# A change to a kernel

A Trainium2 kernel in raw Bass. Each change is traced through the code before it is run; then its result is given, and at the end why.

## The inputs

From the reference program:

~~~python
kernel_name = 'mk_xattn_ffn_d1_seqx_r8_a23d23'
~~~

The reference program's inputs, by name, type and shape:

~~~text
x: float32 [32, 64, 128]
ctx_1024: float32 [32, 64, 128]
fside_BxSx3_0: float32 [32, 64, 3]
L0_xattn_Wq: float32 [128, 128]
L0_xattn_bq: float32 [128]
L0_xattn_Wk: float32 [128, 128]
L0_xattn_bk: float32 [128]
L0_xattn_Wv: float32 [128, 128]
L0_xattn_bv: float32 [128]
L0_xattn_Wo: float32 [128, 128]
L0_xattn_bo: float32 [128]
L0_xattn_dist_emb: float32 [33, 16]
L0_ffn_gate_wi: float32 [128, 512]
L0_ffn_gate_bi: float32 [512]
L0_ffn_gate_wo: float32 [512, 128]
L0_ffn_gate_bo: float32 [128]
L0_ffn_exp_wi: float32 [8, 128, 512]
L0_ffn_exp_bi: float32 [8, 512]
L0_ffn_exp_wo: float32 [8, 512, 128]
L0_ffn_exp_bo: float32 [8, 128]
~~~

## The kernel

This version passes the check below. Parts that the changes do not touch are left out, as marked.

~~~python
from contextlib import ExitStack
import numpy as np
import concourse.bass as bass
from concourse import mybir
F32 = mybir.dt.float32
BF16 = mybir.dt.bfloat16
I32 = mybir.dt.int32
U32 = mybir.dt.uint32
ALU = mybir.AluOpType
ACT = mybir.ActivationFunctionType
AX = mybir.AxisListType
P = 128
# ... lines 13 to 17 left out
CAND = 32
CAP = 128
PRODUCTS = [(0, 0), (0, 1), (0, 2), (1, 0), (1, 1), (2, 0)]
def build(nc, x, ctx_in, pos, Wq, bq, Wk, bk, Wv, bv, Wo, bo, emb, g_wi, g_bi, g_wo, g_bo, e_wi, e_bi, e_wo, e_bo, out):
    B, L, D = x.shape
# ... lines 23 to 25 left out
    T = B * L // P
    F = g_wi.shape[1]
    FC = F // P
    E = e_wi.shape[0]
    NG = 4
    TG = T // NG
# ... lines 32 to 43 left out
    NC = T * CAND // P
    XWW = 3 * D + 4 * E
# ... lines 46 to 48 left out
    with st:
# ... lines 50 to 53 left out
        def sem(name):
# ... lines 55 to 70 left out
        gbo_b = sb("gbo_b", [P, D], F32)
# ... lines 72 to 78 left out
        XW = sb("XW", [P, T, XWW], BF16)
# ... lines 80 to 126 left out
        G1 = sb("G1", [P, T, P], BF16)
        GT1 = sb("GT1", [P, T, P], BF16)
        XC = sb("XC", [P, NC, XWW], BF16)
        OC = sb("OC", [P, NC, D], F32)
        OCr = sb("OCr", [P, NC, D], F32)
        OC3 = sb("OC3", [P, 3, NC, D], BF16)
        G2 = sb("G2", [P, NC, SLOTS], BF16)
# ... lines 134 to 137 left out
        LG = sb("LG", [P, TG, D], F32)
        v8 = sb("v8", [P, T, 8], F32)
        i8 = sb("i8", [P, T, 8], U32)
        i2f = sb("i2f", [P, T, 2], F32)
        vs = sb("vs", [P, T], F32)
        w2 = sb("w2", [P, T, 2], F32)
        eq = sb("eq", [P, 2, T, E], F32)
        we = sb("we", [P, 2, T, E], F32)
        Wt = sb("Wt", [P, T, E], F32)
        Wr = sb("Wr", [P, T, E], F32)
# ... lines 148 to 151 left out
        slot = sb("slot", [P, NC, E], F32)
        GT2 = sb("GT2", [P, NC, E, P], BF16)
        XG = sb("XG", [P, SLOTS], F32)
        he = sb("he", [P, 2, FC, CAP], F32)
        hr = sb("hr", [P, 2, FC, CAP], F32)
        SE = sb("SE", [P, E, FC, CAP], F32)
        eb_exp = sb("eb_exp", [P, E, FC], F32)
        eb_lin = sb("eb_lin", [P, E, FC], F32)
        memc = sb("memc", [P, NC, E], BF16)
        wsl = sb("wsl", [P, E], F32)
        Yr = sb("Yr", [P, 2, 2, D], F32)
        Y3 = sb("Y3", [P, 3, E, D], BF16)
        pair = [st.enter_context(nc.psum_tensor(f"pair{i}", [P, 1024], F32)) for i in range(4)]
        bank = [pair[i // 2][:, 512 * (i % 2):512 * (i % 2) + 512] for i in range(8)]
        SPS = [bank[0], bank[1], bank[2], bank[3]]
        PTP = [bank[4], bank[5]]
# ... lines 168 to 173 stand in the diff
            "pool_const", "d_out", "var_done", "rstd_done", "d_small", "xn_done", "xb_done"))
        var2_done, rstd2_done, d_watt, d_tab, ct_tr, k_mm, v_mm, ct_ev = map(sem, (
            "var2_done", "rstd2_done", "d_watt", "d_tab", "ct_tr", "k_mm", "v_mm", "ct_ev"))
        k_hi, v_ev, xt_tr, q_mm, xt_ev, q_hi, bcol_ready, df_done = map(sem, (
            "k_hi", "v_ev", "xt_tr", "q_mm", "xt_ev", "q_hi", "bcol_ready", "df_done"))
        f_done, sq_done, d2_clamped, sqrt_done, near_done, edge_done, ge_done, d_gate = map(sem, (
            "f_done", "sq_done", "d2_clamped", "sqrt_done", "near_done", "edge_done", "ge_done", "d_gate"))
        d_ew, ao_tr, wo_mm, aot_ev, sub_done, exp_done, pv_mm, p_tr = map(sem, (
            "d_ew", "ao_tr", "wo_mm", "aot_ev", "sub_done", "exp_done", "pv_mm", "p_tr"))
        pt_ev, n2_tr, n2_ev, consts2, h_mm, sg_done, cnt_done, xc_mm = map(sem, (
            "pt_ev", "n2_tr", "n2_ev", "consts2", "h_mm", "sg_done", "cnt_done", "xc_mm"))
        xc_ev, g1_tr, xg_mm, xg_ev, g2_tr, gt2_ev, eh_mm = map(sem, (
            "xc_ev", "g1_tr", "xg_mm", "xg_ev", "g2_tr", "gt2_ev", "eh_mm"))
        se_done, he_done, dve_c, bd_zero, wq_scaled, k_r, q_r, bd_ready = map(sem, (
            "se_done", "he_done", "dve_c", "bd_zero", "wq_scaled", "k_r", "q_r", "bd_ready"))
        x2_done, mv2_done, n2_done, ao_done, lg_mm, lg_ev, rank_mm, cnt_half = map(sem, (
            "x2_done", "mv2_done", "n2_done", "ao_done", "lg_mm", "lg_ev", "rank_mm", "cnt_half"))
        dve_outer, g1_done, slot_mm, dve_inner, g2_done, ws_mm = map(sem, (
            "dve_outer", "g1_done", "slot_mm", "dve_inner", "g2_done", "ws_mm"))
        wsl_done, hr_done, y_mm, yb_done, y3_done, sc_mm, oc3_done = map(sem, (
# ... lines 194 to 201 stand in the diff
        d_cx = [sem(f"d_cx{g}") for g in range(NG)]
        d_x = [sem(f"d_x{g}") for g in range(NG)]
        x_back = [sem(f"x_back{q}") for q in range(NC)]
        d_bb = [sem(f"d_bb{i}") for i in range(4)]
        d_part = {s: [sem(f"d_{s}part{i}") for i in range(2)] for s in "qk"}
        d_stack = {s: [sem(f"d_{s}stack{i}") for i in range(2)] for s in "qk"}
        STORES = 3
        STACKS = {"k": 2, "q": 1}
        def chain(eng, s, first=0):
            n = [0]
            def link(ins):
                n[0] += 1
                ins.then_inc(s, 1)
                eng.wait_ge(s, first + n[0])
            return link, n
# ... lines 217 to 221 left out
        tiles = lambda g: slice(TG * g, TG * (g + 1))
        block = st.enter_context(nc.Block())
        @block.sync
        def _(sp):
            sp.dma_start(posq[:, :, :], pos.rearrange("b l c -> (b l) c").rearrange("(t p) c -> p t c", p=P)).then_inc(d_pos, 16)
            for b2 in range(2):
                src = pos.rearrange("(t b) k c -> b t (k c)", b=2)[b2:b2 + 1]
                sp.dma_start(posk[b2 * L:(b2 + 1) * L].rearrange("p t k c -> p t (k c)"),
                             src.broadcast_to([L, T, L * 3])).then_inc(d_pos, 16)
            for g in range(NG):
# ... lines 232 to 236 left out
            def spread_bins(t):
# ... lines 238 to 241 left out
                sp.dma_start(BB[:, t % 4, :], bins_dram[t].rearrange("j i b m -> j (i b m)").unsqueeze(1).broadcast_to([JB, NB, IB * P])
                             ).then_inc(d_bb[t % 4], 16)
            def store_parts(s, g):
                sp.wait_ge({"q": q_parts, "k": k_parts}[s], g + 1)
                now = slice(GTOK * g, GTOK * (g + 1))
                dst, src = part_dram[s][:, :, now], parts[s][:, g % 2]
                for first, last in ((0, 3), (3, 5), (5, 6)):
                    if s == "k":
                        take = src[:, 0:last - first, :]
                    else:
                        i = PRODUCTS[first][0]
                        take = src[:, i:i + 1, :].broadcast_to([P, last - first, GTOK])
                    sp.dma_start(dst[:, first:last, :], take).then_inc(d_part[s][g % 2], 16)
            def stack_parts(s, g):
# ... lines 256 to 258 left out
                now = slice(GTOK * g, GTOK * (g + 1))
# ... lines 260 to 281 left out
            for t in range(4, T):
# ... lines 283 to 289 left out
                if t == TG + 2:
# ... lines 291 to 293 left out
                    sp.dma_start(gbo_b[:, :], row(g_bo).broadcast_to([P, D])).then_inc(d_gate, 16)
# ... lines 295 to 302 left out
            for g in range(NG):
                sp.wait_ge(x_back[g], outer)
                sp.dma_start(out_dram[:, tiles(g), :], X[:, tiles(g), :]).then_inc(d_out, 16)
            sp.wait_ge(d_out, 16 * NG)
        @block.gpsimd
        def _(pool):
# ... lines 309 to 330 left out
            nc.gpsimd.tensor_tensor(rstd[:, :], vare[:, :], half_neg[:, :], ALU.pow).then_inc(rstd_done, 1)
            pool.wait_ge(rstd_done, 1)
            link(nc.gpsimd.memset(lower[:, :], 1.0))
            link(nc.gpsimd.affine_select(out=lower[:, :], in_=lower[:, :], compare_op=ALU.is_gt, fill=0.0,
                                         base=0, pattern=[[1, P]], channel_multiplier=-1))
            link(nc.gpsimd.memset(ones_bf[:, :], 1.0))
            link(nc.gpsimd.iota(slot_iota[:, :], [[1, CAP]], base=0, channel_multiplier=0, allow_small_or_imprecise_dtypes=True))
            link(nc.gpsimd.iota(exp_iota[:, :], [[1, E]], base=0, channel_multiplier=0, allow_small_or_imprecise_dtypes=True))
            nc.gpsimd.tensor_copy(ident_bf[:, :], ident[:, :]).then_inc(pool_const, 1)
            pool.wait_ge(pool_const, 5)
            pool.wait_ge(d_bo, 16)
            pool.wait_ge(xn_done, NG)
            nc.gpsimd.tensor_tensor(X[:, :, :], X[:, :, :], bo_b[:, :].unsqueeze(1).broadcast_to([P, T, D]), ALU.add).then_inc(xb_done, 1)
            pool.wait_ge(xb_done, 1)
            for g in range(NG):
                pool.wait_ge(var2_done, g + 1)
# ... lines 347 to 352 stand in the diff
            act.dma_start(tab_last[:, :], emb[NB:NB + 1, :].broadcast_to([P, H])).then_inc(d_tab, 16)
            act.dma_start(base_f[:, 0].rearrange("p h c -> p (h c)"), emb[NB:NB + 1, :].broadcast_to([BR, H])).then_inc(d_tab, 16)
            for g in range(NG):
                act.dma_start(CX[:, tiles(g), :], cx_dram[:, tiles(g), :]).then_inc(d_cx[g], 16)
                if g == 0:
                    for i, w in ((1, Wk), (2, Wv)):
                        act.dma_start(w_att[:, i, :], w).then_inc(d_watt, 16)
                    for i, v in enumerate((bq, bk, bv)):
                        act.dma_start(bcols[:, i:i + 1], col(v)).then_inc(d_small, 16)
            for i, w in ((0, Wq), (3, Wo)):
                act.dma_start(w_att[:, i, :], w).then_inc(d_watt2, 16)
            act.dma_start(bo_b[:, :], row(bo).broadcast_to([P, D])).then_inc(d_bo, 16)
            def base_values(a, c):
                nc.scalar.activation(QS[PR_ROWS:KR, a, c:c + 2, :], base_m[:, c:c + 2].unsqueeze(2).broadcast_to([BR, 2, GTOK]),
                                     ACT.Copy).then_inc(base_rows, 1)
            def evac_ct(g):
# ... lines 369 to 372 left out
                nc.scalar.activation(CT[:, g % 2, :].rearrange("p (b i j) -> p b i j", b=BG, j=JB),
                                     PTP[g % 2][:, :].rearrange("p (b j i) -> p b i j", b=BG, j=JB), ACT.Copy).then_inc(ct_ev, 1)
            def k_first(g):
# ... lines 376 to 378 left out
                nc.scalar.activation(parts["k"][:, g % 2, 0, :], bank[g][:, :], ACT.Identity, bias=bcols[:, 1:2]).then_inc(k_hi, 1)
            def values(g):
                act.wait_ge(v_mm, g + 1)
                for h2 in range(2):
                    q = slice(h2 * L, (h2 + 1) * L)
                    nc.scalar.activation(VD[q, BG * g:BG * (g + 1), :, h2 * HD:(h2 + 1) * HD],
                                         (OPS, MPS)[g % 2][q, :].rearrange("p (b c d) -> p b c d", b=BG, c=HP), ACT.Copy).then_inc(v_ev, 1)
# ... lines 386 to 398 left out
            def evac_xt(g):
# ... lines 400 to 402 left out
                nc.scalar.activation(XT[:, g % 2, :], PTP[g % 2][:, :], ACT.Copy).then_inc(xt_ev, 1)
            def q_first(g):
# ... lines 405 to 407 left out
                nc.scalar.activation(parts["q"][:, g % 2, 0, :], bank[g][:, :], ACT.Identity, bias=bcols[:, 3:4]).then_inc(q_hi, 1)
# ... lines 409 to 443 left out
            def aot(t):
# ... lines 445 to 447 left out
                nc.scalar.activation(AOT[:, t % 2, :], MPS[:, 0:P], ACT.Identity, bias=bcols[:, 2:3]).then_inc(aot_ev, 1)
            def first_part(g):
                act.wait_ge(n2_done, g + 1)
                nc.scalar.activation(XW[:, tiles(g), 0:D], XN2[:, tiles(g), :], ACT.Copy).then_inc(p0_done, 1)
            def second_part(g):
                act.wait_ge(x2r_done, g + 1)
                nc.scalar.activation(XW[:, tiles(g), D:2 * D], x2r[:, :, :], ACT.Copy).then_inc(p1_done, 1)
            def evac_n2(g):
# ... lines 456 to 458 left out
                nc.scalar.activation(XN2T[:, GTOK * g:GTOK * (g + 1)], PTP[g % 2][:, :], ACT.Copy).then_inc(n2_ev, 1)
            for t in range(T):
# ... lines 461 to 464 left out
                for half in range(2):
                    act.wait_ge(p_tr, 2 * t + half + 1)
                    nc.scalar.activation(PT[:, t % 2, 4 * half:4 * half + 4, :].rearrange("p c n -> p (c n)"),
                                         PTP[half][:, :], ACT.Copy).then_inc(pt_ev, 1)
# ... lines 469 to 481 left out
            for g in range(NG):
                for c in range(FC):
# ... lines 484 to 487 left out
                    nc.scalar.activation(GE[:, n % 2, :], SPS[n % 4][:, :], ACT.Exp, bias=gb_exp[:, c:c + 1])
                    nc.scalar.activation(GR[:, n % 2, :], SPS[n % 4][:, :], ACT.Relu, bias=gbi[:, c:c + 1]).then_inc(ge_done, 1)
                    if g == 0 and c == 1:
                        aot(T - 1)
                    if c == FC - 2 and g < NG - 1:
                        evac_n2(g + 1)
                if 1 <= g < NG - 1:
# ... lines 495 to 499 left out
            for i in range(2):
                nc.scalar.activation(w_eo[:, 4 * i:4 * i + 4], w_eo[:, 4 * i:4 * i + 4], ACT.Copy, scale=SELU_SCALE).then_inc(eo_scaled, 1)
            for i in range(2):
                act.wait_ge(eb_mm, i + 1)
                nc.scalar.activation(ebo_rows[0:1, 4 * i:4 * i + 4, :].rearrange("a e h -> a (e h)"), SPS[2 + i][0:1, :], ACT.Copy).then_inc(eb_row, 1)
# ... lines 505 to 508 left out
            with act.Fori(0, outer) as ro:
                for q in range(NC):
                    act.wait_ge(xc_mm, ro * NC + q + 1)
                    nc.scalar.activation(XC[:, q, :], bank[q][:, 0:XWW], ACT.Copy).then_inc(xc_ev, 1)
                for half in range(2):
                    act.wait_ge(g1_tr, ro * 2 + half + 1)
                    nc.scalar.activation(GT1[:, half * (T // 2):(half + 1) * (T // 2), :].rearrange("p t n -> p (t n)"),
                                         PTP[half][:, :].bitcast(BF16), ACT.Copy).then_inc(gt1_ev, 1)
                with act.Fori(ro * inner, ro * inner + inner) as k:
                    for i in range(2):
                        act.wait_ge(xg_mm, k * 2 + i + 1)
                        nc.scalar.activation(XG[:, i * 512:(i + 1) * 512], (OPS, MPS)[i][:, :], ACT.Copy).then_inc(xg_ev, 1)
                    def weigh(i):
# ... lines 522 to 527 left out
                        last.then_inc(y0_done, 1)
                    for e in range(E):
# ... lines 530 to 532 left out
                        h = bank[e % 4]
# ... lines 534 to 542 left out
        def _(dve):
# ... lines 544 to 547 left out
            nc.vector.tensor_tensor(df, posq[:, :, :].unsqueeze(2).broadcast_to([P, T, L, 3]), posk, ALU.subtract).then_inc(df_done, 1)
            for g in range(NG):
# ... lines 550 to 552 left out
                if g == 1:
                    dve.wait_ge(d_small, 48)
                    nc.vector.tensor_scalar(bcols[:, 3:4], bcols[:, 0:1], SC, None, ALU.mult).then_inc(bcol_ready, 1)
# ... lines 556 to 559 left out
            nc.vector.tensor_scalar(vare[:, :], mv[:, :, 1], EPS, None, ALU.add).then_inc(var_done, 1)
            dve.wait_ge(d_watt2, 32)
            nc.vector.tensor_scalar(w_q[:, :], w_att[:, 0, :], SC, None, ALU.mult).then_inc(wq_scaled, 1)
            dve.wait_ge(sq_done, 1)
            link(nc.vector.tensor_tensor(d2, df[:, :, :, 0], df[:, :, :, 1], ALU.add))
            link(nc.vector.tensor_tensor(d2, d2, df[:, :, :, 2], ALU.add))
            nc.vector.tensor_scalar(d2, d2, 1e-30, 1e30, ALU.max, ALU.min).then_inc(d2_clamped, 1)
            def split(s, g, first_step=False):
# ... lines 568 to 570 left out
                nc.vector.scalar_tensor_tensor(out=rest[:, :], in0=bank[g][:, :], scalar=bias, in1=p3[:, 0, :],
                                               op0=ALU.add, op1=ALU.subtract).then_inc(done_r, 1)
# ... lines 573 to 575 left out
            def split_end(s, g):
# ... lines 577 to 580 left out
                nc.vector.tensor_tensor(p3[:, 2, :], rest[:, :], p3[:, 1, :], ALU.subtract).then_inc(done, 1)
                dve.wait_ge(done, g + 1)
            def shifts(ts):
                return nc.vector.scalar_tensor_tensor(out=shift[:, ts], in0=mv[:, ts, 0], scalar=-1.0, in1=rstd[:, ts], op0=ALU.mult, op1=ALU.mult)
            dve.wait_ge(rstd_done, 1)
            shifts(slice(0, T)).then_inc(shift_done, 1)
# ... lines 587 to 589 left out
            link(nc.vector.tensor_scalar(dv, dv, NB / MAX_DIST, float(NB), ALU.mult, ALU.min))
            nc.vector.tensor_scalar(rt, dv, 2.0 ** 23, -2.0 ** 23, ALU.add, ALU.add).then_inc(near_done, 1)
            dve.wait_ge(d_tab, 48)
            link(nc.vector.tensor_tensor(tab[:, :], tab[:, :], tab_last[:, :], ALU.subtract))
            link(nc.vector.tensor_copy(tab_h[:, 0], tab[:, :]))
            link(nc.vector.tensor_tensor(tab_r[:, :], tab[:, :], tab_h[:, 0], ALU.subtract))
            link(nc.vector.tensor_copy(tab_h[:, 1], tab_r[:, :]))
            link(nc.vector.tensor_tensor(tab_h[:, 2], tab_r[:, :], tab_h[:, 1], ALU.subtract))
            dve.wait_ge(bd_zero, 1)
            for j in range(JB):
                q = slice(NB * j, NB * (j + 1))
# ... lines 601 to 603 left out
            nc.vector.tensor_tensor(binv[:, :, :], rt, dv, ALU.subtract).then_inc(bins_done, 1)
# ... lines 605 to 608 left out
            link(nc.vector.tensor_tensor(base_f[:, 1, 1, :], odd_even[:, :, 1], odd_even[:, :, 0], ALU.subtract))
            for s in range(3):
                link(nc.vector.tensor_copy(base_s[:, s], base_f[:, 1]))
                if s < 2:
                    link(nc.vector.tensor_tensor(base_f[:, 1], base_f[:, 1], base_s[:, s], ALU.subtract))
            dve.wait_ge(pool_const, 1)
            link(nc.vector.memset(base_m[:, :], 0.0))
            for r in range(BR):
                last = nc.vector.scalar_tensor_tensor(out=base_m[:, :], in0=base_s[:, r % 3, r // 3], scalar=ident[PR_ROWS:KR, PR_ROWS + r:PR_ROWS + r + 1],
                                                      in1=base_m[:, :], op0=ALU.mult, op1=ALU.add)
# ... lines 619 to 629 left out
            def parts2(g):
                dve.wait_ge(p0_done, g + 1)
                nc.vector.tensor_tensor(x2r[:, :, :], XN2[:, tiles(g), :], XW[:, tiles(g), 0:D], ALU.subtract).then_inc(x2r_done, 1)
            def parts2_end(g):
                dve.wait_ge(x2r_done, g + 1)
                dve.wait_ge(p1_done, g + 1)
                nc.vector.tensor_tensor(XW[:, tiles(g), 2 * D:3 * D], x2r[:, :, :], XW[:, tiles(g), D:2 * D], ALU.subtract).then_inc(p2_done, 1)
                dve.wait_ge(p2_done, g + 1)
            def after_attention(r, t):
                if r is not None:
                    dve.wait_ge(wo_mm, r + 1)
                    nc.vector.tensor_tensor(X[:, r, :], X[:, r, :], MPS[:, P:2 * P], ALU.add).then_inc(x2_done, 1)
                if t is not None:
                    dve.wait_ge(pv_mm, t + 1)
                    o = OPS[:, 0:HP * VW].rearrange("p (c w) -> p c w", w=VW)
                    nc.vector.reciprocal(rsum[:, :].rearrange("p (c h) -> p c h", h=2), o[:, :, 2 * HD:VW]).then_inc(rsum_done, 1)
# ... lines 646 to 648 left out
                if t is not None:
# ... lines 650 to 652 left out
                    nc.vector.tensor_tensor(AO[:, t % 2, :].rearrange("p (c h d) -> p c h d", c=HP, h=2),
                                            o[:, :, 0:2 * HD].rearrange("p c (h d) -> p c h d", h=2),
                                            rsum[:, :].rearrange("p (c h) -> p c h", h=2).unsqueeze(3).broadcast_to([P, HP, 2, HD]),
                                            ALU.mult).then_inc(ao_done, 1)
                if r is not None:
                    dve.wait_ge(stats_done, r + 1)
                    nc.vector.bn_aggr(mv[:, r, :], stats[:, r, :]).then_inc(mv2_done, 1)
                    if r % TG == TG - 1:
                        dve.wait_ge(mv2_done, r + 1)
                        g = r // TG
                        nc.vector.tensor_scalar(vare[:, tiles(g)], mv[:, tiles(g), 1], EPS, None, ALU.add).then_inc(var2_done, 1)
# ... lines 664 to 671 left out
            for t in range(T):
# ... lines 673 to 679 left out
                nc.vector.tensor_tensor(PR[:, t % 2].rearrange("p h (i k) -> p h i k", i=2), rows,
                                        mx[:, t % 2].unsqueeze(2).unsqueeze(3).broadcast_to([P, H, 2, L // 2]), ALU.subtract).then_inc(sub_done, 1)
                if t + 2 < T:
                    one_hot(t + 2)
                if t >= 1:
                    after_attention(t - 2 if t >= 2 else None, t - 1)
                if t == 0:
                    split_end("q", NG - 1)
                if t >= 6 and t % TG == 2:
                    shifts2(t // TG - 1)
                if 7 <= t < T - 1 and t % TG == 3:
                    parts2(t // TG - 1)
                if t >= 8 and t % TG == 0:
                    parts2_end(t // TG - 2)
                if t == 9:
                    dve.wait_ge(d_gate, 64)
                    nc.vector.tensor_scalar(w_go[:, :, :], w_go[:, :, :], SELU_SCALE, None, ALU.mult)
                    nc.vector.tensor_scalar(gb_exp[:, :], gbi[:, :], float(np.log(SELU_ALPHA)), None, ALU.add).then_inc(consts2, 1)
# ... lines 698 to 714 stand in the diff
                link(nc.vector.tensor_copy(i2f[:, ts, :], i8[:, ts, 0:2]))
                for k_ in range(2):
                    last = nc.vector.tensor_tensor(eq[:, k_, ts], i2f[:, ts, k_:k_ + 1].broadcast_to([P, T, E]), e_(exp_iota), ALU.is_equal)
                link(last)
# ... lines 719 to 729 stand in the diff
                    dve.wait_ge(ge_done, n + 1)
                    if c == 0 and g >= 2:
                        dve.wait_ge(lg_mm, g - 1)
                    nc.vector.scalar_tensor_tensor(out=SG[:, g % 2, c, :], in0=GE[:, n % 2, :], scalar=SELU_ALPHA,
# ... lines 734 to 739 stand in the diff
                    dve.wait_ge(gb_ready, 1)
                    shifts2(NG - 1)
                    parts2(NG - 2)
                    dve.wait_ge(d_ew, 16 * (2 * E + 2))
                    nc.vector.tensor_scalar(eb_lin[:, :, :], ebi[:, :, :], -SELU_ALPHA, None, ALU.add)
# ... lines 745 to 757 stand in the diff
            link(nc.vector.tensor_scalar(rank[:, :], Ub[:, :], -FAR, FAR, ALU.mult, ALU.add))
            dve.wait_ge(rank_mm, 1)
            link(nc.vector.tensor_tensor(rank[:, :], rank[:, :], MPS[:, T * E:T * E + T], ALU.add))
            nc.vector.reduce_max(cnt[:, 0:1], MPS[:, T * E + T:T * E + 2 * T], AX.X)
            link(nc.vector.reduce_sum(cnt[:, 2:], MPS[:, 0:T * E].rearrange("p (t e) -> p e t", e=E), AX.X))
            link(nc.vector.reduce_max(cnt[:, 1:2], cnt[:, 2:], AX.X))
            nc.vector.tensor_scalar(cnt[:, 0:1], cnt[:, 0:1], float(CAND - 1), float(CAND), ALU.add, ALU.max)
            link(nc.vector.tensor_scalar(cnt[:, 1:2], cnt[:, 1:2], float(CAP - 1), float(CAP), ALU.add, ALU.max))
            link(nc.vector.tensor_scalar(cnt[:, 1:2], cnt[:, 1:2], float(MAXRI * CAP), None, ALU.min))
# ... lines 767 to 778 stand in the diff
            inner = dve.value_load(cnt_i[0:1, 1:2], min_val=1, max_val=MAXRI)
            OSTEPS, ISTEPS = 10, 2
            dve.wait_ge(g1_zero, 1)
            with dve.Fori(0, outer) as ro:
                olink, on = chain(dve, dve_outer, ro * OSTEPS)
                for j in range(TG):
                    last = nc.vector.tensor_tensor(G1[:, j::TG, j * CAND:(j + 1) * CAND],
                                                   rank[:, j::TG].unsqueeze(2).broadcast_to([P, NC, CAND]),
                                                   slot_iota[:, 0:CAND].unsqueeze(1).broadcast_to([P, NC, CAND]), ALU.is_equal)
                last.then_inc(g1_done, 1)
                dve.wait_ge(g1_done, ro + 1)
                olink(nc.vector.tensor_scalar(rank[:, :], rank[:, :], -float(CAND), None, ALU.add))
                olink(nc.vector.memset(OC[:, :, :], 0.0))
                dve.wait_ge(mem_mm, ro + 1)
                nc.vector.tensor_copy(memc[:, :, :], OPS[:, 0:NC * E].rearrange("p (q e) -> p q e", e=E)).then_inc(mem_ev, 1)
                dve.wait_ge(mem_ev, ro + 1)
                olink(nc.vector.tensor_scalar(slot[:, :, :], memc[:, :, :], -FAR, FAR, ALU.mult, ALU.add))
                dve.wait_ge(slot_mm, ro + 1)
                olink(nc.vector.tensor_tensor(slot[:, :, :], slot[:, :, :], MPS[:, 0:NC * E].rearrange("p (q e) -> p q e", e=E), ALU.add))
                with dve.Fori(ro * inner, ro * inner + inner) as k:
                    ilink, inn = chain(dve, dve_inner, k * ISTEPS)
                    for q in range(NC):
                        last = nc.vector.tensor_tensor(G2[:, q, :].rearrange("p (e s) -> p e s", e=E),
                                                       slot[:, q, :].unsqueeze(2).broadcast_to([P, E, CAP]),
                                                       slot_iota[:, :].unsqueeze(1).broadcast_to([P, E, CAP]), ALU.is_equal)
                        last.then_inc(g2_done, 1)
                    dve.wait_ge(g2_done, k * NC + NC)
                    ilink(nc.vector.tensor_scalar(slot[:, :, :], slot[:, :, :], -float(CAP), None, ALU.add))
                    def evac_gt2(q):
                        dve.wait_ge(g2_tr, k * NC + q + 1)
                        nc.vector.tensor_copy(GT2[:, q].rearrange("p e n -> p (e n)"), PTP[q % 2][:, :].bitcast(BF16)).then_inc(gt2_ev, 1)
                    def selu(e):
                        dve.wait_ge(he_done, k * E + e + 1)
                        for c in range(FC // 2, FC):
                            last = nc.vector.tensor_scalar(hr[:, e % 2, c, :], bank[e % 4][:, c * CAP:(c + 1) * CAP],
                                                           eb_lin[:, e, c:c + 1], -SELU_ALPHA, ALU.add, ALU.max)
                        last.then_inc(hr_done, 1)
                        dve.wait_ge(hr_done, k * E + e + 1)
                        nc.vector.scalar_tensor_tensor(out=SE[:, e], in0=he[:, e % 2], scalar=SELU_ALPHA, in1=hr[:, e % 2],
                                                       op0=ALU.min, op1=ALU.add).then_inc(se_done, 1)
                    def weigh_rest(i):
                        dve.wait_ge(y0_done, k * NY + i + 1)
                        for j in range(2):
                            e = 2 * i + j
                            last = nc.vector.scalar_tensor_tensor(out=Yr[:, i % 2, j], in0=YB[i][:, j * D:(j + 1) * D], scalar=wsl[:, e:e + 1],
                                                                  in1=Y3[:, 0, e, :], op0=ALU.mult, op1=ALU.subtract)
                        last.then_inc(yr_done, 1)
                        dve.wait_ge(yr_done, k * NY + i + 1)
                        es = slice(2 * i, 2 * i + 2)
                        nc.vector.tensor_copy(Y3[:, 1, es], Yr[:, i % 2]).then_inc(yb_done, 1)
                        dve.wait_ge(yb_done, k * NY + i + 1)
                        nc.vector.tensor_tensor(Y3[:, 2, es], Yr[:, i % 2], Y3[:, 1, es], ALU.subtract).then_inc(y3_done, 1)
# ... lines 831 to 833 left out
                    nc.vector.reduce_sum(wsl[:, :], OPS[:, 0:3 * E].rearrange("p (e s) -> p e s", s=3), AX.X).then_inc(wsl_done, 1)
# ... lines 835 to 844 left out
                    ilink(nc.vector.tensor_tensor(OC[:, :, :], OC[:, :, :], bank[4][:, :].rearrange("p (q h) -> p q h", q=NC), ALU.add))
                    assert inn[0] == ISTEPS, inn
                for i in range(2):
                    qs = slice(2 * i, 2 * i + 2)
                    olink(nc.vector.tensor_copy(OC3[:, 0, qs], OC[:, qs, :]))
                    olink(nc.vector.tensor_tensor(OCr[:, qs, :], OC[:, qs, :], OC3[:, 0, qs], ALU.subtract))
                    olink(nc.vector.tensor_copy(OC3[:, 1, qs], OCr[:, qs, :]))
                    nc.vector.tensor_tensor(OC3[:, 2, qs], OCr[:, qs, :], OC3[:, 1, qs], ALU.subtract).then_inc(oc3_done, 1)
                for q in range(NC):
                    dve.wait_ge(back_mm, ro * NC + q + 1)
                    nc.vector.tensor_tensor(X[:, tiles(q), :], X[:, tiles(q), :], bank[q][:, :].rearrange("p (t h) -> p t h", t=TG), ALU.add).then_inc(x_back[q], 1)
                for q in range(NC):
# ... lines 857 to 859 left out
        def _(pe):
            mm, tr = nc.tensor.matmul, nc.tensor.transpose
            def ctx_transposes(g):
# ... lines 863 to 865 left out
                for u in range(TG):
                    last = tr(PTP[g % 2][:, u * P:(u + 1) * P], CX[:, TG * g + u, :], ident[:, :])
                last.then_inc(ct_tr, 1)
            def project_kv(g):
                pe.wait_ge(ct_ev, g + 1)
                mm(bank[g][:, :], w_att[:, 1, :], CT[:, g % 2, :], start=True, stop=True).then_inc(k_mm, 1)
# ... lines 872 to 874 left out
                for b in range(BG):
                    for h2 in range(2):
                        last = mm((OPS, MPS)[g % 2][h2 * L:(h2 + 1) * L, b * L:(b + 1) * L],
# ... lines 878 to 883 left out
            for g in range(NG):
                project_kv(g)
                if g + 2 < NG:
                    ctx_transposes(g + 2)
            def x_transposes(g):
# ... lines 889 to 891 left out
                else:
                    pe.wait_ge(ct_ev, NG)
                for u in range(TG):
                    last = tr(PTP[g % 2][:, u * P:(u + 1) * P], XN[:, g % 2, u, :], ident[:, :])
                last.then_inc(xt_tr, 1)
            def project_q(g):
                pe.wait_ge(xt_ev, g + 1)
                pe.wait_ge(k_r, g + 1)
                mm(bank[g][:, :], w_q[:, :], XT[:, g % 2, :], start=True, stop=True).then_inc(q_mm, 1)
# ... lines 901 to 904 left out
            def biases(t):
# ... lines 906 to 913 left out
                for i in range(IB):
                    ih, i8_ = i // 8, i % 8
                    o = SPS[two + ih][:, :].rearrange("p (h i j) -> p i h j", h=H, i=8)[:, i8_]
                    for s in range(3):
                        mm(o, OH[:, t % 2, i * P:(i + 1) * P], BD[:, s], start=(i8_ == 0 and s == 0), stop=False, skip_group_check=True)
            def scores(t):
# ... lines 920 to 925 left out
                for b2 in range(2):
                    q0 = (t % TG) * P + b2 * L
                    for c in range(HP):
                        for ih in range(2):
                            last = mm(SPS[two + ih][b2 * L:(b2 + 1) * L, c * L:(c + 1) * L],
# ... lines 931 to 934 left out
            def p_transposes(t):
                pe.wait_ge(exp_done, t + 1)
                for half in range(2):
                    if t >= 1:
                        pe.wait_ge(pt_ev, 2 * (t - 1) + half + 1)
                    else:
                        pe.wait_ge(xt_ev, NG)
                    for c in range(4):
                        cc = 4 * half + c
                        last = tr(PTP[half][:, c * P:(c + 1) * P], PR[:, t % 2, 2 * cc:2 * cc + 2, :].rearrange("p h k -> p (h k)"), ident[:, :])
                    last.then_inc(p_tr, 1)
            def p_v(t):
                if t >= 1:
                    pe.wait_ge(ao_done, t)
                else:
                    pe.wait_ge(v_ev, 2 * NG)
                for c in range(HP):
                    if c % 4 == 0:
                        pe.wait_ge(pt_ev, 2 * t + c // 4 + 1)
                    for b2 in range(2):
                        last = mm(OPS[b2 * L:(b2 + 1) * L, c * VW:(c + 1) * VW], PT[:, t % 2, c, b2 * L:(b2 + 1) * L],
                                  VD[:, 2 * t + b2, c, :], start=True, stop=True)
                last.then_inc(pv_mm, 1)
            def ao_transpose(t):
# ... lines 959 to 961 left out
                tr(MPS[:, 0:P], AO[:, t % 2, :], ident[:, :]).then_inc(ao_tr, 1)
            def out_project(t):
                pe.wait_ge(aot_ev, t + 1)
                mm(MPS[:, P:2 * P], AOT[:, t % 2, :], w_att[:, 3, :], start=True, stop=True).then_inc(wo_mm, 1)
# ... lines 966 to 973 left out
            def n2_transposes(g):
# ... lines 975 to 979 left out
                for u in range(TG):
                    last = tr(PTP[g % 2][:, u * P:(u + 1) * P], XN2[:, TG * g + u, :], ident[:, :])
                last.then_inc(n2_tr, 1)
            def hidden(g, c):
# ... lines 984 to 992 left out
                mm(SPS[n % 4][:, :], w_gi[:, c * P:(c + 1) * P], XN2T[:, GTOK * g:GTOK * (g + 1)], start=True, stop=True).then_inc(h_mm, 1)
# ... lines 994 to 1008 left out
                    out_project(t - 1)
                if t + 2 < T:
                    scores(t + 2)
            def gate_correction():
                for c in range(FC):
                    last = mm(OPS[:, 0:D], neg_alpha[:, :], w_go[:, c, :], start=(c == 0), stop=(c == FC - 1))
                last.then_inc(gb_mm, 1)
            def expert_corrections():
                for i in range(2):
                    pe.wait_ge(eo_scaled, i + 1)
                    for c in range(FC // 2):
                        last = mm(SPS[2 + i][0:1, :], neg_alpha[:, 0:1], w_eo[:, 4 * i:4 * i + 4, c, :], start=(c == 0), stop=(c == FC // 2 - 1))
                    last.then_inc(eb_mm, 1)
            def logits(g):
                pe.wait_ge(sg_done, FC * (g + 1))
                if g >= 2:
# ... lines 1025 to 1037 stand in the diff
            n2_transposes(1)
            out_project(T - 1)
            pe.wait_ge(consts2, 1)
            gate_correction()
            for g in range(1, NG):
                for c in range(FC):
                    hidden(g, c)
                if g < NG - 1:
                    n2_transposes(g + 1)
# ... lines 1047 to 1057 stand in the diff
            inner = pe.value_load(cnt_i[0:1, 1:2], min_val=1, max_val=MAXRI)
            pe.wait_ge(eb_row, 2)
            with pe.Fori(0, outer) as ro:
                pe.wait_ge(g1_done, ro + 1)
                for q in range(NC):
                    for j in range(TG):
                        last = mm(OPS[:, q * E:(q + 1) * E], G1[:, TG * q + j, :], XW[:, TG * q + j, 3 * D + 3 * E:], start=(j == 0), stop=(j == TG - 1))
                last.then_inc(mem_mm, 1)
                def places():
                    pe.wait_ge(mem_ev, ro + 1)
                    for q in range(NC - 1):
                        mm(MPS[:, (q + 1) * E:NC * E].rearrange("p (q e) -> p q e", e=E), ones_bf[:, :],
# ... lines 1070 to 1086 stand in the diff
                        pe.wait_ge(xc_ev, ro * NC + q + 1)
                        for s in range(3):
                            for i in range(2):
                                last = mm((OPS, MPS)[i][:, :], XC[:, q, s * D:(s + 1) * D], G2[:, q, i * 512:(i + 1) * 512],
                                          start=(q == 0 and s == 0), stop=(q == NC - 1 and s == 2))
                                if q == NC - 1 and s == 2:
                                    last.then_inc(xg_mm, 1)
                    def g2_transposes(q):
                        if q >= 2:
                            pe.wait_ge(gt2_ev, k * NC + q - 1)
                        pb = PTP[q % 2][:, :].bitcast(BF16)
                        for e in range(E):
                            last = tr(pb[:, e * P:(e + 1) * P], G2[:, q, e * CAP:(e + 1) * CAP], ident_bf[:, :])
                        last.then_inc(g2_tr, 1)
                    def hidden(e):
                        if e >= 4:
                            pe.wait_ge(se_done, k * E + e - 3)
                        b = bank[e % 4]
                        for c in range(FC):
                            last = mm(b[:, c * CAP:(c + 1) * CAP], w_ei[:, e, c * P:(c + 1) * P], XG[:, e * CAP:(e + 1) * CAP],
                                      start=True, stop=True)
                        last.then_inc(eh_mm, 1)
                    def output(e):
# ... lines 1110 to 1113 left out
                        if e == 4:
                            pe.wait_ge(gt2_ev, k * NC + NC)
                        if e == E - 2:
                            pe.wait_ge(yr_done, k * NY + 1)
                        o = YB[i][:, j * D:(j + 1) * D]
                        mm(o, ones_row[:, :], ebo_rows[:, e, :], start=True, stop=False)
                        for c in range(FC):
                            last = mm(o, SE[:, e, c, :], w_eo[:, e, c, :], start=False, stop=(c == FC - 1))
                        if j == 1:
                            last.then_inc(y_mm, 1)
                    def scatter(i):
                        pe.wait_ge(y3_done, k * NY + i + 1)
                        for q in range(NC):
                            for e in range(2 * i, 2 * i + 2):
                                for s in range(3):
                                    last = mm(PTP[0][:, q * D:(q + 1) * D], GT2[:, q, e, :], Y3[:, s, e, :],
                                              start=(i == 0 and q == 0 and e == 0 and s == 0), stop=(e == E - 1 and s == 2), skip_group_check=True)
                        return last
                    pe.wait_ge(gt1_ev, ro * 2 + 2)
# ... lines 1133 to 1136 left out
                    for e in range(E):
                        for q in range(NC):
                            last = mm(OPS[:, 3 * e:3 * e + 3], G2[:, q, e * CAP:(e + 1) * CAP],
                                      XC[:, q, 3 * D + e:3 * D + 3 * E:E], start=(q == 0), stop=(q == NC - 1))
# ... lines 1141 to 1153 left out
                for q in range(NC):
                    if q % 2 == 0:
                        pe.wait_ge(oc3_done, ro * 2 + q // 2 + 1)
                    for j in range(TG):
                        for s in range(3):
                            last = mm(bank[q][:, j * D:(j + 1) * D], GT1[:, TG * q + j, :], OC3[:, s, q, :], start=(s == 0), stop=(s == 2))
# ... lines 1160 to 1178 left out
~~~

## The check

Each version is built for the chip and then run in the instruction-level simulator with its race detector on. The run must end, and the outputs must be finite and agree with the reference within bounds. A version can fail by a data race, a semaphore race, a deadlock, NaN or inf, wrong values, a read of memory that it has not written, or a refusal by the build. The simulator fills memory that was never written with NaN and refuses most reads of bytes that still belong to an earlier tile. The race detector takes semaphore waits and drains, with what follows from them, as order. Queue order serves between TensorE's matmuls and transposes, except in the row-tile case below; on another engine it does not order a compute instruction's write after an earlier compute instruction's read, whatever the distance. It also counts as data races, when nothing orders them, two engines on one PSUM bank and 32-partition quadrant, reads included; two matmuls from different row tiles of one tiling mode into one bank and quadrant; and two Pool instructions in which different Q7 cores both read or both write the same 16 partitions, the cores being counted from each operand's start partition. A wait on an engine's compute instruction covers its earlier compute instructions. Most reads of SBUF or PSUM bytes last written under another tensor's name are refused, padding included.

## Change 1, to the kernel above

~~~diff
--- before.py
+++ after.py
@@ -168,6 +168,7 @@
         OPS, MPS = bank[6], bank[7]
         YB = [OPS, MPS, PTP[1], OPS]
         NY = len(YB)
+        LGB = [PTP[0], PTP[1], MPS, SPS[0]]
         d_pos, bins_done, d_binw, oh_done, q_parts, k_parts, s_mm, pool_c = map(sem, (
             "d_pos", "bins_done", "d_binw", "oh_done", "q_parts", "k_parts", "s_mm", "pool_c"))
         pool_const, d_out, var_done, rstd_done, d_small, xn_done, xb_done = map(sem, (
@@ -194,8 +195,8 @@
             "wsl_done", "hr_done", "y_mm", "yb_done", "y3_done", "sc_mm", "oc3_done"))
         shift_done, p0_done, p1_done, p2_done, x2r_done, eb_mm, eb_row = map(sem, (
             "shift_done", "p0_done", "p1_done", "p2_done", "x2r_done", "eb_mm", "eb_row"))
-        mem_mm, mem_ev, y0_done, yr_done, gt1_ev, eo_scaled, g1_zero = map(sem, (
-            "mem_mm", "mem_ev", "y0_done", "yr_done", "gt1_ev", "eo_scaled", "g1_zero"))
+        mem_mm, mem_ev, y0_done, yr_done, gt1_ev, eo_scaled, g1_zero, vs_done, w3_done = map(sem, (
+            "mem_mm", "mem_ev", "y0_done", "yr_done", "gt1_ev", "eo_scaled", "g1_zero", "vs_done", "w3_done"))
         gb_mm, gb_ready, back_mm, d_watt2, d_bo, base_ready, base_rows = map(sem, (
             "gb_mm", "gb_ready", "back_mm", "d_watt2", "d_bo", "base_ready", "base_rows"))
         rsum_done, stats_done, vd_zero = map(sem, ("rsum_done", "stats_done", "vd_zero"))
@@ -347,6 +348,18 @@
                 nc.gpsimd.tensor_tensor(rstd[:, tiles(g)], vare[:, tiles(g)], half_neg[:, tiles(g)], ALU.pow).then_inc(rstd2_done, 1)
             pool.wait_ge(mv2_done, T)
             nc.gpsimd.memset(G1[:, :, :].rearrange("p t n -> p (t n)").bitcast(F32), 0.0).then_inc(g1_zero, 1)
+            pool.wait_ge(f_done, 1)
+            pool.wait_ge(vs_done, 1)
+            link(nc.gpsimd.tensor_tensor(w2[:, :, :], v8[:, :, 0:2], vs[:, :].unsqueeze(2).broadcast_to([P, T, 2]), ALU.mult))
+            for k_ in range(2):
+                last = nc.gpsimd.tensor_tensor(we[:, k_], eq[:, k_], w2[:, :, k_:k_ + 1].broadcast_to([P, T, E]), ALU.mult)
+            link(last)
+            link(nc.gpsimd.tensor_tensor(Wt[:, :, :], we[:, 0], we[:, 1], ALU.add))
+            w3 = [XW[:, :, 3 * D + s * E:3 * D + (s + 1) * E] for s in range(3)]
+            link(nc.gpsimd.tensor_copy(w3[0], Wt[:, :, :]))
+            link(nc.gpsimd.tensor_tensor(Wr[:, :, :], Wt[:, :, :], w3[0], ALU.subtract))
+            link(nc.gpsimd.tensor_copy(w3[1], Wr[:, :, :]))
+            nc.gpsimd.tensor_tensor(w3[2], Wr[:, :, :], w3[1], ALU.subtract).then_inc(w3_done, 1)
         @block.scalar
         def _(act):
             act.dma_start(tab[:, :], emb[0:NB, :].unsqueeze(0).broadcast_to([JB, NB, H])).then_inc(d_tab, 16)
@@ -698,17 +711,20 @@
             after_attention(None, T - 1)
             after_attention(T - 2, None)
             dve.wait_ge(pool_const, 5)
-            def top2(g):
-                dve.wait_ge(lg_mm, g + 1)
-                nc.vector.tensor_tensor(LG[:, :, :], (OPS, MPS)[g % 2][:, :].rearrange("p (t h) -> p t h", t=TG),
-                                        gbo_b[:, :].unsqueeze(1).broadcast_to([P, TG, D]), ALU.add).then_inc(lg_ev, 1)
-                dve.wait_ge(lg_ev, g + 1)
-                for u in range(TG):
+            def gate_logits(g, us, n, o):
+                dve.wait_ge(lg_mm, n)
+                nc.vector.tensor_tensor(LG[:, us, :], o[:, :].rearrange("p (t h) -> p t h", t=TG)[:, us, :],
+                                        gbo_b[:, :].unsqueeze(1).broadcast_to([P, us.stop - us.start, D]), ALU.add).then_inc(lg_ev, 1)
+                dve.wait_ge(lg_ev, n)
+            def maxima(g, us):
+                for u in range(us.start, us.stop):
                     last = nc.vector.max(v8[:, TG * g + u, :], LG[:, u, :])
                 link(last)
-                for u in range(TG):
+            def places_of_maxima(g, us):
+                for u in range(us.start, us.stop):
                     last = nc.vector.max_index(i8[:, TG * g + u, :], v8[:, TG * g + u, :], LG[:, u, :])
-                link(last)
+                return last
+            every = slice(0, TG)
             def choose():
                 ts = slice(0, T)
                 e_ = lambda a: a[:, :].unsqueeze(1).broadcast_to([P, T, E])
@@ -719,11 +735,7 @@
                 link(nc.vector.tensor_tensor(XW[:, ts, 3 * D + 3 * E:], eq[:, 0, ts], eq[:, 1, ts], ALU.add))
                 nc.vector.reduce_max(Ub[:, ts], XW[:, ts, 3 * D + 3 * E:], AX.X).then_inc(f_done, 1)
                 link(nc.vector.tensor_tensor(vs[:, ts], v8[:, ts, 0], v8[:, ts, 1], ALU.add))
-                link(nc.vector.reciprocal(vs[:, ts], vs[:, ts]))
-                link(nc.vector.tensor_tensor(w2[:, ts, :], v8[:, ts, 0:2], vs[:, ts].unsqueeze(2).broadcast_to([P, T, 2]), ALU.mult))
-                for k_ in range(2):
-                    last = nc.vector.tensor_tensor(we[:, k_, ts], eq[:, k_, ts], w2[:, ts, k_:k_ + 1].broadcast_to([P, T, E]), ALU.mult)
-                link(last)
+                nc.vector.reciprocal(vs[:, ts], vs[:, ts]).then_inc(vs_done, 1)
             for g in range(NG):
                 for c in range(FC):
                     n = FC * g + c
@@ -734,6 +746,12 @@
                                                    in1=GR[:, n % 2, :], op0=ALU.min, op1=ALU.add).then_inc(sg_done, 1)
                     if n == 1:
                         after_attention(T - 1, None)
+                    if g == 2 and c == 0:
+                        parts2(NG - 1)
+                    if g == 3 and c == 0:
+                        link(places_of_maxima(1, every))
+                    if g == 3 and c == 1:
+                        parts2_end(NG - 1)
                 if g == 0:
                     dve.wait_ge(gb_mm, 1)
                     nc.vector.tensor_tensor(gbo_b[:, :], gbo_b[:, :], OPS[:, 0:D], ALU.add).then_inc(gb_ready, 1)
@@ -745,13 +763,18 @@
                     nc.vector.tensor_scalar(eb_exp[:, :, :], ebi[:, :, :], float(np.log(SELU_ALPHA)), None, ALU.add).then_inc(consts2, 1)
                     dve.wait_ge(consts2, 2)
                 if g >= 1:
-                    top2(g - 1)
+                    gate_logits(g - 1, every, g, (OPS, MPS)[(g - 1) % 2])
+                    maxima(g - 1, every)
+                    if g != 2:
+                        link(places_of_maxima(g - 1, every))
                 if g == 1:
                     parts2_end(NG - 2)
-                    parts2(NG - 1)
-                if g == 2:
-                    parts2_end(NG - 1)
-            top2(NG - 1)
+            for u in range(TG):
+                one = slice(u, u + 1)
+                gate_logits(NG - 1, one, NG + u, LGB[u])
+                maxima(NG - 1, one)
+                last = places_of_maxima(NG - 1, one)
+            link(last)
             choose()
             ts = slice(0, T)
             FAR = 4.0 * B * L
@@ -767,12 +790,6 @@
             link(nc.vector.tensor_copy(cnt_i[:, :], cnt[:, 0:2]))
             nc.vector.tensor_scalar(cnt_i[:, 0:1], cnt_i[:, 0:1], CAND.bit_length() - 1, None, ALU.logical_shift_right).then_inc(cnt_half, 1)
             nc.vector.tensor_scalar(cnt_i[:, 1:2], cnt_i[:, 1:2], CAP.bit_length() - 1, None, ALU.logical_shift_right).then_inc(cnt_done, 1)
-            link(nc.vector.tensor_tensor(Wt[:, ts, :], we[:, 0, ts], we[:, 1, ts], ALU.add))
-            w3 = [XW[:, ts, 3 * D + s * E:3 * D + (s + 1) * E] for s in range(3)]
-            link(nc.vector.tensor_copy(w3[0], Wt[:, ts, :]))
-            link(nc.vector.tensor_tensor(Wr[:, ts, :], Wt[:, ts, :], w3[0], ALU.subtract))
-            link(nc.vector.tensor_copy(w3[1], Wr[:, ts, :]))
-            link(nc.vector.tensor_tensor(w3[2], Wr[:, ts, :], w3[1], ALU.subtract))
             dve.wait_ge(cnt_half, 1)
             dve.wait_ge(cnt_done, 1)
             outer = dve.value_load(cnt_i[0:1, 0:1], min_val=1, max_val=P // CAND)
@@ -1025,13 +1042,15 @@
                     pe.wait_ge(lg_ev, g - 1)
                 else:
                     pe.wait_ge(x2_done, T)
-                o = (OPS, MPS)[g % 2]
+                last_group = g == NG - 1
                 if g == 0:
                     pe.wait_ge(gb_ready, 1)
                 for u in range(TG):
+                    o = LGB[u] if last_group else (OPS, MPS)[g % 2]
                     for c in range(FC):
                         last = mm(o[:, u * D:(u + 1) * D], SG[:, g % 2, c, u * P:(u + 1) * P], w_go[:, c, :], start=(c == 0), stop=(c == FC - 1))
-                last.then_inc(lg_mm, 1)
+                    if last_group or u == TG - 1:
+                        last.then_inc(lg_mm, 1)
             hidden(0, 2)
             ao_transpose(T - 1)
             hidden(0, 3)
@@ -1047,11 +1066,11 @@
                 logits(g - 1)
             pe.wait_ge(pool_const, 5)
             logits(NG - 1)
-            expert_corrections()
             pe.wait_ge(f_done, 1)
             mm(MPS[:, 0:T * E].rearrange("p (t e) -> p t e", e=E), ones_bf[:, :], XW[:, :, 3 * D + 3 * E:], start=True, stop=True)
             mm(MPS[:, T * E:T * E + T], lower[:, :], Ub[:, :], start=True, stop=True)
             mm(MPS[:, T * E + T:T * E + 2 * T], ones_bf[:, :], Ub[:, :], start=True, stop=True).then_inc(rank_mm, 1)
+            expert_corrections()
             pe.wait_ge(cnt_done, 1)
             pe.wait_ge(d_ew, 16 * (2 * E + 2))
             outer = pe.value_load(cnt_i[0:1, 0:1], min_val=1, max_val=P // CAND)
@@ -1070,17 +1089,19 @@
                            memc[:, q:q + 1, :].broadcast_to([P, NC - 1 - q, E]), start=(q == 0), stop=False, skip_group_check=True)
                     mm(MPS[:, 0:NC * E].rearrange("p (q e) -> p q e", e=E), lower[:, :], memc[:, :, :], start=False, stop=True,
                        skip_group_check=True).then_inc(slot_mm, 1)
-                for q in range(NC):
-                    if q == 1:
-                        places()
-                    for j in range(TG):
-                        last = mm(bank[q][:, 0:XWW], G1[:, TG * q + j, :], XW[:, TG * q + j, :], start=(j == 0), stop=(j == TG - 1))
-                    last.then_inc(xc_mm, 1)
-                for half in range(2):
+                def g1_transposes(half):
                     pb = PTP[half][:, :].bitcast(BF16)
                     for u in range(T // 2):
                         last = tr(pb[:, u * P:(u + 1) * P], G1[:, half * (T // 2) + u, :], ident_bf[:, :])
                     last.then_inc(g1_tr, 1)
+                g1_transposes(0)
+                places()
+                pe.wait_ge(w3_done, 1)
+                for q in range(NC):
+                    for j in range(TG):
+                        last = mm(bank[q][:, 0:XWW], G1[:, TG * q + j, :], XW[:, TG * q + j, :], start=(j == 0), stop=(j == TG - 1))
+                    last.then_inc(xc_mm, 1)
+                g1_transposes(1)
                 with pe.Fori(ro * inner, ro * inner + inner) as k:
                     for q in range(NC):
                         pe.wait_ge(g2_done, k * NC + q + 1)
~~~

### Trace

1. Hunks in order.
- `LGB = [PTP[0], PTP[1], MPS, SPS[0]]`: banks 4, 5, 7, 0.
- New semaphores `vs_done`, `w3_done`.
- Pool gains the `w2`, `we`, `Wt`, `Wr`, `w3` chain, behind `f_done` and `vs_done`, ending on `w3_done`.
- DVE `top2` is split into `gate_logits`, `maxima`, `places_of_maxima`; touches `LG`, `v8`, `i8`, `lg_mm`, `lg_ev`.
- `choose` ends at the reciprocal with `vs_done`.
- `parts2(3)`, `places_of_maxima(1)`, `parts2_end(3)` move into the c loop.
- The last group is evacuated per tile from `LGB[u]` with count `NG + u`.
- DVE `w3` chain removed.
- PE `logits(3)` writes `LGB[u]`, one `lg_mm` increment per tile.
- `expert_corrections()` moves after `rank_mm`; banks 2, 3.
- Outer PE loop: `g1_transposes(0)`, `places()`, `w3_done` wait, gather matmuls, `g1_transposes(1)`.

2. Shapes. A bank viewed as `(t h)` with t=TG gives TG·D=512; `w_att[:, i, :]` contracts over 128, so D=128, TG=4, T=16, NC=16·32/128=4. `w_eo` halves of 4 give E=8. `hidden(0, 3)` and the expert hidden's `bank[e % 4]` of FC·CAP=512 give FC=4.

3. Counts of `lg_mm`/`lg_ev`. PE increments: g=0,1,2 give 1,2,3; g=3 gives 4,5,6,7. DVE waits: `gate_logits(g-1, every, g, ...)` 1,2,3, then `NG + u` = 4..7. Each call raises `lg_ev` once and waits n, so 1..7 agree. PE's `lg_ev >= g - 1` is 1 for g=2 and 2 for g=3. DVE's `lg_mm, g - 1` is 1 and 2, unaffected.

4. Does `logits(3)` collide with a reader of its new banks? It waits `sg_done` 16 and `lg_ev` 2.
- Bank 7 (u=2): last read by `gate_logits(1)`, which is `lg_ev` 2. Covered.
- Bank 0 (u=3): `SPS[n % 4]` with n=12 read by ACT Exp/Relu; `sg_done` 16 follows `ge_done` 16, which covers it.
- Banks 4, 5: last read by `evac_n2(2)` and `evac_n2(3)`; the latter is issued on ACT at g=2, c=2, before the activation raising `ge_done` 16, so that wait covers it.
- OPS (bank 6), read by `gate_logits(2)` without a PE wait for `lg_ev` 3, is not in `LGB`.
- While DVE reads bank 4 after `lg_mm` 4, PE writes bank 5, then 7, then 0: four distinct banks, no shared bank. Columns `u * D` match `[:, us, :]` of the view.

5. `LG` reuse. g=1: gate(0), maxima, linked places(0). g=2: gate(1), maxima(1), no places. g=3, c=0: `link(places_of_maxima(1, every))`, then gate(2) at the end of g=3 overwrites `LG` after that linked read. Then maxima(2), linked places(2). Final loop: u=0 writes `LG[:,0]` after the link; u=1 writes `LG[:,1]` while unlinked `max_index` reads `LG[:,0]`: different bytes. The closing `link(last)` orders all `i8` writes before `choose` copies them. `v8` for group 1 was linked in `maxima`.

6. `x2r` with moved parts. `parts2(2)` at g=0, `parts2_end(2)` at g=1 ends with `dve.wait_ge(p2_done, g + 1)`, after `p1_done` 3, so ACT's read of `x2r` is done. `parts2(3)` at g=2, c=0 then waits `p0_done` 4 and rewrites `x2r`. Order is kept. Deadlock question: DVE blocks on `p0_done` 4 after `sg_done` 9, and on `p1_done` 4 after `sg_done` 14. ACT calls `first_part(3)` and `second_part(3)` in lines 495–499, left out. Both waits came earlier before (end of g=1, end of g=2), so ACT reaches those calls without the later `sg_done`. The reverse, ACT blocking on `x2r_done` 4: if `second_part(3)` sits after ACT's g=2, DVE raises it at n=8, needing from ACT only `ge_done` 9 and `p0_done` 4. If it sat after g=1, ACT would hold `ge_done` 9 and block; the old placement `parts2_end(3)` at end of g=2, parallel to `parts2(2)` at g=0 and its end at g=1, points to the former, though the lines are not printed.

7. Pool chain reads. `eq` is linked before `f_done`; `vs` and `v8` are complete at `vs_done`, which follows both. The removed link on the reciprocal: DVE no longer reads `vs`. All operands are SBUF, 128 partitions from 0, so each core stays on its own 16 partitions. Steps are linked; the two `we` writes are disjoint and the link on the last covers both. The two `we` instructions read the same `w2` partitions from the same cores. Pool's `link` definition is in lines 309–330, left out; its counter runs on from its earlier four uses. `w3` columns 384..407 are disjoint from columns 408..415 that DVE and PE read. Pool runs mult, add, subtract and a cast copy; `tensor_tensor` with a stride-0 broadcast is a 3-D pattern like the `bo_b` add, and no PSUM operand appears.

8. Readers of `w3`. The gather `mm(bank[q][:, 0:XWW], ..., XW[:, TG*q+j, :])` follows `pe.wait_ge(w3_done, 1)`; the constant 1 holds on every trip. `mem_mm` reads only `3*D + 3*E:`. The other columns are covered through `g1_done`.

9. `expert_corrections` later. It writes banks 2, 3 after `rank_mm`; DVE then reads MPS and ACT reads banks 2, 3 only after `eb_mm`. Earlier readers of those banks ended by `sg_done` 16. `pe.wait_ge(eb_row, 2)` still precedes the loop. The `rank_mm` writes to MPS follow `f_done`, which follows `lg_ev` 7.

10. `g1_transposes(0)` earlier, bank 4. Trip 0: last reader is `gate_logits(3, u=0)`, before `g1_done` 1 on DVE. Trip ro≥1: DVE's `OC += bank[4]` and `evac_gt2` precede `g1_done` ro+1; ACT's GT1 copy was waited at `gt1_ev` ro·2+2 in the prior trip. ACT reads bank 4 only after its four `xc_mm` waits and `g1_tr` ro·2+1; PE next writes bank 4 after `gt1_ev`. ACT's XC copies read banks 0–3. `g1_tr` still counts 1, 2 per trip. Bank 0 gather on trip 0 follows `lg_ev` 7 through `g1_done`; on later trips the position after `g1_done` is unchanged.

11. `places()` accumulation. MPS group is issued whole, `start=(q == 0)`; the transposes clear bits in bank 4 only, per the Trainium skill page "PSUM — Partial Sum Buffer". It waits `mem_ev` ro+1, which DVE raises after `mem_mm`, already issued. No cycle: `w3_done` needs only `vs_done`.

12. Weighing. No printed line yields a race, cycle or unwritten read. The riskiest new access is `logits(3)` writing banks 5 and 0, closed by `pe.wait_ge(sg_done, FC * (g + 1))` through `ge_done` 16. Residual risk lies in the unprinted ACT placement of `second_part(3)` and in Pool's arithmetic. The forecast is a pass.

Verdict before the run: it passes the check (chance of passing: 80 in 100).

### Result

The version passed the check.

## Why change 1 passed

A near version failed with a data race:

~~~text
PsumBankConflict: PSUM bank conflict (core 0): DVE READ(pair3) and the earlier PE WRITE(pair3) both use PSUM bank 7, partitions 0-31, and nothing orders them: the earlier instruction is PE instruction #1900 and engine DVE is only synchronized with PE instructions through #1888.
Prior Instruction I-3874 :  PE Matmult out=[dt.float32@pair3_set+896:[[1024, 128], [1, 128]]] in=[dt.float32@w_go_set+384:[[512, 128], [1, 128]], dt.float32@SG_set+3968:[[4096, 128], [1, 128]]] start_tensor_calc=False stop_tensor_calc=True tile_size=(128, 128) tile_position=(0, 0)  update:S[lg_mm]++1
[cut]
~~~

From that version to this one:

~~~diff
--- before.py
+++ after.py
@@ -169,4 +169,5 @@
         YB = [OPS, MPS, PTP[1], OPS]
         NY = len(YB)
+        LGB = [PTP[0], PTP[1], MPS, SPS[0]]
         d_pos, bins_done, d_binw, oh_done, q_parts, k_parts, s_mm, pool_c = map(sem, (
             "d_pos", "bins_done", "d_binw", "oh_done", "q_parts", "k_parts", "s_mm", "pool_c"))
@@ -711,7 +712,7 @@
             after_attention(T - 2, None)
             dve.wait_ge(pool_const, 5)
-            def gate_logits(g, us, n):
+            def gate_logits(g, us, n, o):
                 dve.wait_ge(lg_mm, n)
-                nc.vector.tensor_tensor(LG[:, us, :], (OPS, MPS)[g % 2][:, :].rearrange("p (t h) -> p t h", t=TG)[:, us, :],
+                nc.vector.tensor_tensor(LG[:, us, :], o[:, :].rearrange("p (t h) -> p t h", t=TG)[:, us, :],
                                         gbo_b[:, :].unsqueeze(1).broadcast_to([P, us.stop - us.start, D]), ALU.add).then_inc(lg_ev, 1)
                 dve.wait_ge(lg_ev, n)
@@ -763,5 +764,5 @@
                     dve.wait_ge(consts2, 2)
                 if g >= 1:
-                    gate_logits(g - 1, every, g)
+                    gate_logits(g - 1, every, g, (OPS, MPS)[(g - 1) % 2])
                     maxima(g - 1, every)
                     if g != 2:
@@ -771,5 +772,5 @@
             for u in range(TG):
                 one = slice(u, u + 1)
-                gate_logits(NG - 1, one, NG + u)
+                gate_logits(NG - 1, one, NG + u, LGB[u])
                 maxima(NG - 1, one)
                 last = places_of_maxima(NG - 1, one)
@@ -1043,8 +1044,8 @@
                     pe.wait_ge(x2_done, T)
                 last_group = g == NG - 1
-                o = (OPS, MPS)[g % 2]
                 if g == 0:
                     pe.wait_ge(gb_ready, 1)
                 for u in range(TG):
+                    o = LGB[u] if last_group else (OPS, MPS)[g % 2]
                     for c in range(FC):
                         last = mm(o[:, u * D:(u + 1) * D], SG[:, g % 2, c, u * P:(u + 1) * P], w_go[:, c, :], start=(c == 0), stop=(c == FC - 1))
~~~

The exposed place is the per-tile evacuation of the last group. `logits(3)` raises `lg_mm` after each tile (`if last_group or u == TG - 1`), so the DVE read of tile u is ordered only after that tile's matmuls, while PE goes on with later tiles.

In the near version `o = (OPS, MPS)[g % 2]` put all four tiles of g=3 in MPS, bank 7. The message names a DVE read of bank 7 and a PE write at `pair3_set+896`, which is 512 + 3·128: tile u=3, with `stop_tensor_calc=True`. DVE was synchronized through #1888 and the write is #1900; the 12 from #1889 through #1900 match three tiles of 4 matmuls, so the read is likely `gate_logits` for u=0. The columns are disjoint, but the check and the Trainium skill page "PSUM — Partial Sum Buffer" both count two engines on one bank and quadrant as a collision.

The line that keeps it right is `o = LGB[u] if last_group else (OPS, MPS)[g % 2]`, with `LGB` on banks 4, 5, 7, 0 and `gate_logits(NG - 1, one, NG + u, LGB[u])` reading the same bank. The original kernel used one bank safely because its single increment followed all four tiles. Earlier readers of the borrowed banks are covered by `sg_done` 16 and `lg_ev` 2. A chip run: not run.

The trace in hindsight. The forecast was right. Step 4 decided it: four distinct banks while DVE reads after each `lg_mm` increment, the very line the near version lacked. One count is false: step 7 gives Pool's `link` four earlier uses, but five are printed (the `lower` memset, `affine_select`, the `ones_bf` memset and two `iota` calls); the verdict does not rest on that count. Step 12 ranked the earlier readers of banks 5 and 0 as the top risk; the near run points instead at the tile-by-tile overlap closed in step 4. Step 6 rested on a guess about the left-out ACT placement of `second_part(3)`, step 7 on the left-out Pool `link`, and step 2 inferred its sizes. The pass settles, for the simulator on these inputs, the deadlock doubt and Pool's arithmetic; later outer trips are settled only if they ran.

To carry over. When one semaphore increment after a run of matmuls is split into one per tile so that another engine reads PSUM early, check that each tile read lies in a bank and quadrant that the remaining matmuls do not write without a wait for that read, and that the earlier readers of any borrowed bank are waited for.
